# A change to a kernel

A Trainium2 kernel in Tile. Each change is traced through the code before it is run; then its result is given, and at the end why.

## The inputs

From the reference program:

~~~python
kernel_name = 'mk_recurrent_d1_jaxref_r8_1856e0'
~~~

The reference program's inputs, by name, type and shape:

~~~text
L0_attn_x: float32 [2, 1024, 512]
L0_attn_w_qkv: float32 [1536, 512]
L0_attn_b_qkv: float32 [1536]
L0_attn_w_out: float32 [512, 512]
L0_attn_b_out: float32 [512]
L0_ffn_w_gate: float32 [8, 170, 64]
L0_ffn_w_up: float32 [8, 170, 64]
L0_ffn_w_down: float32 [8, 64, 170]
~~~

## The kernel

This version passes the check below. Parts that the changes do not touch are left out, as marked.

~~~python
from contextlib import ExitStack
import numpy as np
import concourse.bass as bass
import concourse.tile as tile
from concourse import mybir
from concourse.masks import make_identity
from concourse._compat import with_exitstack
F32 = mybir.dt.float32
F32R = mybir.dt.float32r
BF16 = mybir.dt.bfloat16
AF = mybir.ActivationFunctionType
ALU = mybir.AluOpType
AX = mybir.AxisListType
PSUM = bass.MemoryType.PSUM
DRAM = bass.MemoryType.DRAM
P = 128
B, S, D = 2, 1024, 512
NT = B * S
H, HD = 32, 16
NG = H // 4
KD = D // P
C8, H8 = D // 8, 170
HID = 8 * H8
NM = (HID + P - 1) // P
EPS = 1e-5
BIG = 1e30
ROW_M, ROW_A = 16, 17
NR = 128
# ... lines 29 to 40 left out
    for (j, i, k), sign in s.items():
        assert (i, k) not in terms
# ... lines 43 to 45 left out
TERMS = octonion_terms()
@with_exitstack
def kernel_body(
# ... lines 49 to 55 left out
    bv: bass.AP,
    bo: bass.AP,
    wg: bass.AP,
    wu: bass.AP,
    wd: bass.AP,
    cmask: bass.AP,
    calibi: bass.AP,
    conehot: bass.AP,
    csel: bass.AP,
# ... lines 65 to 262 stand in the diff
    vp = ctx.enter_context(tc.tile_pool(name="vp", bufs=2))
# ... lines 264 to 276 stand in the diff
        for n in range(2):
            nc.sync.dma_start(
                out=t[:, n].rearrange("p k w h e -> p (k w h e)"), in_=wqk[2 * gp[1] + n]
            )
        wq_raw[gp] = t
    def compact_wq(gp):
        t = wq_raw.pop(gp)
        w = wqp.tile([P, KD, 2, P], F32, tag="wq", name=f"wq_{gp[0]}_{gp[1]}")
        for n in range(2):
            for k in range(KD):
                nc.gpsimd.tensor_copy(
                    w[:, k, :, n * 64 : (n + 1) * 64].rearrange("p w (h d) -> p w h d", d=HD),
# ... lines 289 to 298 stand in the diff
                out=bqk_sb[n * 64 + i * HD : n * 64 + (i + 1) * HD, :, :],
                in_=bqk[i * 32 : i * 32 + HD, :].rearrange(
# ... lines 301 to 314 stand in the diff
    nc.gpsimd.memset(mask16, 0.0)
    nc.gpsimd.affine_select(
        out=mask16,
        in_=mask16,
        pattern=[[1, P]],
        compare_op=ALU.is_ge,
        fill=-BIG,
# ... lines 322 to 344 stand in the diff
            if kt == 0 and c == 0:
                v = vp.tile([P, 8, 16 * VC + 16], F32, tag="v", name=f"v_{b}_{hh}")
                v_tiles[b, hh] = v
                nc.gpsimd.memset(v, 1.0)
            if c == 0:
                box[kt] = ps_m.tile([P, 512], F32, tag="m", name=f"pv_{b}_{hh}_{kt}")
            ps = box[kt]
            pe(
                nc.tensor.matmul(
                    ps[:, 0:256],
                    lhsT=xnT[:, c, b * S + kt * P : b * S + (kt + 1) * P],
                    rhs=wv_sb[:, c, hh * 256 : (hh + 1) * 256],
                    start=(c == 0),
                    stop=(c == KD - 1),
                )
            )
            if c == KD - 1:
                nc.vector.tensor_tensor(
                    v_tiles[b, hh][:, kt, 0 : 16 * VC].rearrange("p (h e) -> p h e", e=VC)[
                        :, :, 0:HD
                    ],
                    ps[:, 0:256].rearrange("p (h d) -> p h d", d=HD),
                    bv_sb[:, hh * 256 : (hh + 1) * 256].rearrange("p (h d) -> p h d", d=HD),
                    ALU.add,
                )
        return [
            (1024, lambda kt=kt, c=c: product(kt, c), "v" if c == KD - 1 else None)
            for kt in range(8)
            for c in range(KD)
        ]
    def qk_items(b, gp):
        box = {}
        def product(which, c, kt):
            if (which, c, kt) == (0, 0, 0):
                compact_wq((b, gp))
                parts[b, gp] = [
                    spill.tile([2, P, S], F32, tag=f"sp{w}", name=f"sp_{b}_{gp}_{w}")
                    for w in range(2)
                ]
                n = b * NP + gp + 1
                if n < B * NP:
                    load_wq((n // NP, n % NP))
            if kt == 0:
                box["ps"] = ps_m.tile([P, 512], F32, tag="m", name=f"pqk_{b}_{gp}_{which}_{c}")
            ps = box["ps"]
            pe(
                nc.tensor.matmul(
                    ps,
                    lhsT=wq_tiles[b, gp][:, kt, which, :],
                    rhs=xnT[:, kt, b * S + c * 512 : b * S + (c + 1) * 512],
                    start=(kt == 0),
                    stop=(kt == KD - 1),
                )
            )
            if kt < KD - 1:
                return
            bias = bqk_sb[:, which, gp : gp + 1]
            st = stg.tile([P, 2, 512], F32R, tag="st", name=f"st_{b}_{gp}_{which}_{c}")
            nc.scalar.activation(st[:, 0, :], ps, AF.Identity, bias=bias)
            nc.vector.scalar_tensor_tensor(
                st[:, 1, :], ps, bias, st[:, 0, :].bitcast(F32), ALU.add, ALU.subtract
            )
            nc.sync.dma_start(
                out=parts[b, gp][which][:, :, c * 512 : (c + 1) * 512].rearrange(
                    "l p n -> p l n"
                ),
                in_=st.bitcast(F32),
            )
        return [
            (2048, lambda w=w, c=c, kt=kt: product(w, c, kt), "qk" if kt == KD - 1 else None)
            for w in range(2)
            for c in range(2)
            for kt in range(KD)
        ]
    def heads(t, l, g, first, n):
        lo = (g % 2) * 64
        return t[l, lo : lo + 64, first : first + n].rearrange("(h d) n -> d h n", d=HD)
    def fill_k(b, g, half):
# ... lines 423 to 428 left out
        nc.sync.dma_start(
            out=k[64:66].bitcast(F32),
            in_=al_dram[:, 4 * g : 4 * g + 4, half * 512 : half * 512 + 512],
        )
    def fill_q(b, g, half):
        q = q_of(b, g, half)
        for r in range(4):
            nc.sync.dma_start(
                out=q[r * HD : (r + 1) * HD].bitcast(F32),
# ... lines 438 to 444 stand in the diff
                tiles["mx"] = wk.tile([P, 4, 4], F32, tag="mx", name=f"mx_{b}_{g}_{qc}")
                tiles["part"] = wk.tile([P, 16], F32, tag="part", name=f"mp_{b}_{g}_{qc}")
            t = 4 * qc + tl
            n = 512 if c < qc else (tl + 1) * P
            ps = ps_x.tile([P, 512], F32, tag="x", name=f"s1_{b}_{g}_{t}_{c}_{i}")
# ... lines 450 to 456 stand in the diff
                )
            )
            pm = tiles["part"][:, tl * 4 + i : tl * 4 + i + 1]
            if c < qc:
                nc.vector.tensor_reduce(pm, ps, AX.X, ALU.max)
                return
            scr = wk.tile([P, 512], F32, tag="scr", name=f"scr_{b}_{g}_{t}_{i}", bufs=1)
            nc.vector.tensor_tensor_reduce(
                out=scr[:, :n],
                in0=ps[:, :n],
                in1=mask[:, 512 - n : 512],
                scale=1.0,
# ... lines 469 to 485 left out
    def place_max(b, g, qc, tiles):
        q = q_of(b, g, qc)
        ps = ps_m.tile([P, 512], F32, tag="m", name=f"pm_{b}_{g}_{qc}")
        for tl in range(4):
            pe(
                nc.tensor.transpose(
                    ps[0:8, tl * P : (tl + 1) * P],
                    tiles["rm"][:, tl].rearrange("p h l -> p (h l)"),
                    ident,
                )
            )
# ... lines 497 to 503 stand in the diff
    p_tiles, po_tiles = {}, {}
    def width(qc, kt):
        return 512 - max(0, kt * P - qc * 512)
    def exp_step(b, g, qc, kt, i):
        q, k = q_of(b, g, qc), k_of(b, g, kt // 4)
        if i == 0:
            p_tiles[b, g, qc, kt] = pp.tile(
                [P, 4, 512], F32, tag="p", name=f"p_{b}_{g}_{qc}_{kt}"
            )
        w = width(qc, kt)
        ps = ps_e.tile([P, 512], F32, tag="e", name=f"s2_{b}_{g}_{qc}_{kt}_{i}")
# ... lines 515 to 526 left out
    def value_step(b, g, qc, kt):
        last = 4 * qc + 3
        if kt == 0:
            po_tiles[b, g, qc] = ps_o.tile([P, 512], F32, tag="po", name=f"po_{b}_{g}_{qc}")
        po = po_tiles[b, g, qc]
# ... lines 532 to 546 left out
            posb = wk.tile([P, 512], F32, tag="posb", name=f"posb_{b}_{g}_{qc}", bufs=1)
            nc.scalar.copy(posb, po)
            po_tiles[b, g, qc] = posb
    def normalise(b, g, qc):
        posb = po_tiles.pop((b, g, qc))
        o = op.tile([P, 4, 64], F32, tag="o", name=f"o_{b}_{g}_{qc}")
        pt = ps_m.tile([P, 4, 4, 32], F32, tag="m", name=f"pt_{b}_{g}_{qc}")
        for tl in range(4):
# ... lines 555 to 569 left out
        n = b * (S // P) + 4 * qc
        nc.sync.dma_start(
            out=att[n : n + 4, :, g * 64 : (g + 1) * 64].rearrange("t p n -> p t n"), in_=o
        )
    def out_items(b, qc):
        turned, fetched, box = {}, {}, {}
        def fetch(t):
            ot = wk.tile([P, D], F32, tag="ot", name=f"ot_{b}_{t}")
            nc.sync.dma_start(out=ot, in_=att[b * (S // P) + t])
            fetched[t] = ot
        def turn(t):
            ot = fetched.pop(t)
            pt = ps_m.tile([P, 512], F32, tag="m", name=f"pot_{b}_{t}")
            for c in range(KD):
                pe(
                    nc.tensor.transpose(
                        pt[:, c * P : (c + 1) * P],
                        ot[:, c * P : (c + 1) * P],
                        ident,
                    )
                )
            oT = wk.tile([P, KD, P], F32, tag="oT", name=f"oT_{b}_{t}")
            nc.scalar.copy(oT.rearrange("p c q -> p (c q)"), pt)
            turned[t] = oT
# ... lines 594 to 606 stand in the diff
                    lhsT=turned[t][:, c, :],
                    rhs=wo_sb[:, c, :],
                    start=(c == 0),
                    stop=(c == KD - 1),
                )
# ... lines 612 to 626 stand in the diff
            turn(t + 1)
# ... lines 628 to 641 stand in the diff
    exps = [(u, kt, i) for u in range(NU) for kt in range(4 * units[u][2] + 4) for i in range(4)]
    vals = [(u, kt) for u in range(NU) for kt in range(4 * units[u][2] + 4)]
    maxs, mtiles = [], []
    for u in range(NU):
        its, t = max_items(*units[u])
        mtiles.append(t)
        maxs += [(u, n, len(its), cost, emit) for n, (cost, emit) in enumerate(its)]
    size = [4 * (1280 + 2048 * qc) for _, _, qc in units]
    at = [sum(size[:u]) for u in range(NU + 1)]
# ... lines 651 to 657 stand in the diff
        for it in items:
            side.append((lo + (hi - lo) * done / total, ok, it))
            done += it[0]
# ... lines 661 to 695 stand in the diff
    for n in order:
        if n in seen:
            continue
        k = n
        while k > 0 and side[k - 1][2][2] is None:
            k -= 1
        while True:
            if k not in seen:
                seen.add(k)
                firsts.append(k)
            if side[k][2][2] is not None:
# ... lines 707 to 713 stand in the diff
    o_free = [0.0]
    p_ready, placed, fill_at = {}, {}, []
    link = [0.0]
    turns, norms = [], []
    HELD = 1e12
# ... lines 719 to 722 left out
    def run_act(t, cost):
        act[0] = max(act[0], t) + cost
        return act[0]
    def run_dve(t, cost):
        dve[0] = max(dve[0], t) + cost
        return dve[0]
    qk_done = []
    def try_fill():
# ... lines 731 to 744 stand in the diff
            pos = at[u] + sum(4 * width(units[u][2], k) for k in range(kt)) + i * width(
                units[u][2], kt
            )
        best = None
        def offer(ready, rank, go):
            nonlocal best
            start = max(ready, now[0])
            key = (start if start > now[0] + 60 else now[0], rank)
            if best is None or key < best[0]:
                best = (key, start, go)
        if turns:
            u, ready = turns[0]
            def go(u=u):
# ... lines 758 to 763 left out
        if norms:
            u, ready = norms[0]
            def go(u=u):
# ... lines 767 to 772 left out
        if V[0] < len(vals) and vals[V[0]] in p_ready:
            u, kt = vals[V[0]]
            def go(u=u, kt=kt):
# ... lines 776 to 778 left out
                if kt == 4 * units[u][2] + 3:
                    o_free[0] = run_act(now[0] + 100, 600)
                    norms.append((u, o_free[0] + 100))
# ... lines 782 to 784 left out
            offer(vready, 2, go)
        if S_[0] < len(side):
            due, ok, (cost, emit, kind) = side[S_[0]]
            if ok():
                def go(cost=cost, emit=emit, kind=kind):
# ... lines 790 to 795 stand in the diff
                        return
                    if kind == "v":
                        end = run_dve(now[0] + 100, 450)
                    elif kind == "qk":
                        end = run_dve(run_act(now[0] + 100, 700), 750)
                        done_qk[0] += 1
                        if done_qk[0] % 4 == 0:
                            qk_done.append(end + 4000)
                    elif kind == "t":
                        end = run_act(now[0] + 100, 600)
# ... lines 806 to 812 stand in the diff
            if fills[0] > 4 * g + 1 + 2 * units[u][2] and (n or u < 2 or u - 2 in placed):
                mpos = at[u] + (at[u + 1] - at[u]) * n / count
                def go(u=u, n=n, count=count, cost=cost, emit=emit):
                    emit()
                    M[0] += 1
                    now[0] += cost * 0.46
                    end = run_dve(now[0] + 100, cost * 1.1 + 190)
# ... lines 820 to 826 left out
        if E[0] < len(exps):
            u, kt, i = exps[E[0]]
            cell = E[0] // 4
            if u in placed and V[0] >= cell - 1:
                def go(u=u, kt=kt, i=i):
# ... lines 832 to 835 left out
                    now[0] += w * 0.46 + (100 if kt >= 4 * qc else 0)
                    end = run_act(now[0] + 100, w * 0.86 + 70)
                    take(e_free)[0] = end
# ... lines 839 to 847 stand in the diff
    pos = np.arange(1 - S, 1, dtype=np.float32)
    alibi = np.float32(4.0) * (slopes[:, None] * pos[None, :])
    onehot = np.zeros((H, NG, P), np.float32)
    for h in range(H):
        onehot[h, h // 4, 32 * (h % 4) + ROW_A] = 1.0
    mask = np.where(
# ... lines 854 to 866 left out
def _layout(i):
    a = {k: np.asarray(v) for k, v in i.items()}
    w, bias = a["L0_attn_w_qkv"], a["L0_attn_b_qkv"]
    wqk = np.zeros((NG, P, KD, 2, 4, 32), w.dtype)
# ... lines 871 to 888 left out
def kernel(**inputs):
# ... lines 890 to 893 left out
    for name, v in _layout(inputs).items():
        v = np.ascontiguousarray(v)
        arrays[f"in_{name}_dram"] = v
        args.append(
            nc.dram_tensor(
# ... lines 899 to 901 left out
    args.append(nc.dram_tensor("out_0_dram", (NT, D), F32, kind="ExternalOutput").ap())
# ... lines 903 to 906 left out
~~~

## The check

Each version is built for the chip and then run in the instruction-level simulator with its race detector on. The run must end, and the outputs must be finite and agree with the reference within bounds. A version can fail by a data race, a semaphore race, a deadlock, NaN or inf, wrong values, a read of memory that it has not written, or a refusal by the build. The simulator fills memory that was never written with NaN and refuses most reads of bytes that still belong to an earlier tile. Tile gives a tile its slot at its first write; tiles of one tag take their slots in the order in which the code first writes them, while other ready work may be reordered; a deadlock over slots is found when the kernel is built. The race detector takes semaphore waits and drains, with what follows from them, as order. Queue order serves between TensorE's matmuls and transposes, except in the row-tile case below; on another engine it does not order a compute instruction's write after an earlier compute instruction's read, whatever the distance. It also counts as data races, when nothing orders them, two engines on one PSUM bank and 32-partition quadrant, reads included; two matmuls from different row tiles of one tiling mode into one bank and quadrant; and two Pool instructions in which different Q7 cores both read or both write the same 16 partitions, the cores being counted from each operand's start partition. A wait on an engine's compute instruction covers its earlier compute instructions. Most reads of SBUF or PSUM bytes last written under another tensor's name are refused, padding included.

## Change 1, to the kernel above

~~~diff
--- before.py
+++ after.py
@@ -65,198 +65,12 @@
     out: bass.AP,
 ):
     nc = tc.nc
+    NP = NG // 2
+    VC = HD + 1
+    TT = NT // P
     const = ctx.enter_context(tc.tile_pool(name="const", bufs=1))
-    ident = const.tile([P, P], F32, name="ident")
-    make_identity(nc, ident)
-    eps = const.tile([P, 1], F32, name="eps")
-    nc.gpsimd.memset(eps, EPS)
-    xnT = const.tile([P, KD, NT], F32, name="xnT")
     dram = ctx.enter_context(tc.tile_pool(name="dram", bufs=1, space=DRAM))
-    gate = dram.tile([NT // P, P, D], F32, name="gate")
-    att = dram.tile([NT // P, P, D], F32, name="att")
-    with ExitStack() as ff:
-        wpool = ff.enter_context(tc.tile_pool(name="ffw", bufs=1))
-        mg = wpool.tile([P, KD, HID], F32R, name="mg")
-        mu = wpool.tile([P, KD, HID], F32R, name="mu")
-        md = wpool.tile([P, NM, D], F32R, name="md")
-        ones = wpool.tile([64, P], F32, name="ones")
-        nc.gpsimd.memset(ones, 1.0)
-        scale = {n: wpool.tile([P, 3], F32, name=f"sc_{n}") for n in "gud"}
-        copies = [0]
-        def signed_copy(dst, src, sign):
-            n = copies[0] % 4
-            copies[0] += 1
-            if n == 1:
-                nc.scalar.mul(dst, src, sign)
-            elif n == 3:
-                nc.gpsimd.tensor_scalar_mul(dst, src, sign)
-            else:
-                nc.vector.tensor_scalar_mul(dst, src, sign)
-        with tc.tile_pool(name="prep", bufs=2) as prep, tc.tile_pool(
-            name="xin", bufs=6
-        ) as xin, tc.tile_pool(name="nat", bufs=1) as natp, tc.tile_pool(
-            name="ps_tr", bufs=3, space=PSUM
-        ) as ps_tr, tc.tile_pool(name="ps_sum", bufs=2, space=PSUM) as ps_sum:
-            def load_weight(src, name):
-                w = prep.tile([P, HID], F32, tag="w", name=f"w_{name}", bufs=3)
-                nc.scalar.dma_start(out=w[0:64, :], in_=src)
-                nc.scalar.dma_start(out=w[64:128, :], in_=src)
-                return w
-            def ternary(w, name):
-                part = prep.tile([64, 1], F32, tag="part", name=f"part_{name}")
-                nc.vector.tensor_reduce(
-                    part, w[0:64, :], AX.X, ALU.add, apply_absolute_value=True
-                )
-                tot = ps_sum.tile([P, 1], F32, tag="tot", name=f"tot_{name}")
-                nc.tensor.matmul(tot, lhsT=ones, rhs=part, start=True, stop=True)
-                sc = scale[name]
-                n = 1.0 / (64 * HID)
-                nc.vector.tensor_scalar_mul(sc[:, 0:1], tot, n)
-                nc.vector.tensor_scalar_mul(sc[:, 1:2], sc[:, 0:1], 0.5)
-                nc.vector.tensor_scalar_mul(sc[:, 2:3], sc[:, 0:1], -0.5)
-                q = prep.tile([P, HID], F32, tag="q", name=f"q_{name}")
-                nc.vector.tensor_scalar(q, w, sc[:, 2:3], None, ALU.is_lt)
-                nc.vector.scalar_tensor_tensor(w, w, sc[:, 1:2], q, ALU.is_gt, ALU.subtract)
-            def expand_in(w, m):
-                for kt in range(KD):
-                    for k in range(8):
-                        for r in range(2):
-                            j, sign = TERMS[2 * kt + r, k]
-                            signed_copy(
-                                m[r * 64 : (r + 1) * 64, kt, k * H8 : (k + 1) * H8],
-                                w[r * 64 : (r + 1) * 64, j * H8 : (j + 1) * H8],
-                                sign,
-                            )
-            def expand_down(w):
-                nat = natp.tile([P, 4, HID], F32, name="nat")
-                for kp in range(4):
-                    for r in range(2):
-                        for i in range(8):
-                            j, sign = TERMS[i, 2 * kp + r]
-                            signed_copy(
-                                nat[r * 64 : (r + 1) * 64, kp, i * H8 : (i + 1) * H8],
-                                w[r * 64 : (r + 1) * 64, j * H8 : (j + 1) * H8],
-                                sign,
-                            )
-                for mt in range(NM):
-                    fs = min(P, HID - mt * P)
-                    pt = ps_tr.tile([P, 512], F32, tag="tr", name=f"ptd_{mt}")
-                    for kp in range(4):
-                        nc.tensor.transpose(
-                            pt[:fs, kp * P : (kp + 1) * P],
-                            nat[:, kp, mt * P : mt * P + fs],
-                            ident,
-                        )
-                    nc.scalar.copy(md[:fs, mt, :], pt[:fs, :])
-            def layer_norm(t):
-                xt = xin.tile([P, D], F32, tag="xt", name=f"xt_{t}")
-                nc.sync.dma_start(out=xt, in_=x[t * P : (t + 1) * P, :])
-                st = prep.tile([P, 6], F32, tag="st", name=f"st_{t}")
-                nc.vector.bn_stats(st, xt)
-                mv = prep.tile([P, 2], F32, tag="mv", name=f"mv_{t}")
-                nc.vector.bn_aggr(mv, st)
-                sd = prep.tile([P, 1], F32, tag="sd", name=f"sd_{t}")
-                nc.scalar.activation(sd, mv[:, 1:2], AF.Sqrt, bias=eps)
-                rs = prep.tile([P, 1], F32, tag="rs", name=f"rs_{t}")
-                nc.vector.reciprocal(rs, sd)
-                xn = xin.tile([P, D], F32, tag="xn", name=f"xn_{t}", bufs=3)
-                nc.vector.tensor_scalar(xn, xt, mv[:, 0:1], rs, ALU.subtract, ALU.mult)
-                pt = ps_tr.tile([P, KD, P], F32, tag="tr", name=f"ptx_{t}")
-                for c in range(KD):
-                    nc.tensor.transpose(pt[:, c, :], xn[:, c * P : (c + 1) * P], ident)
-                nc.scalar.copy(xnT[:, :, t * P : (t + 1) * P], pt)
-            al_dram = dram.tile([2, H, S], F32, name="al_dram")
-            al = natp.tile([H, S], F32, tag="al", name="al")
-            nc.scalar.dma_start(out=al, in_=calibi)
-            al2 = natp.tile([H, 2, S], F32R, tag="al2", name="al2")
-            nc.vector.tensor_copy(al2[:, 0, :], al)
-            nc.vector.tensor_tensor(al2[:, 1, :], al, al2[:, 0, :].bitcast(F32), ALU.subtract)
-            for n in range(2):
-                nc.sync.dma_start(out=al_dram[n], in_=al2[:, n, :].bitcast(F32))
-            wgt = load_weight(wg, "g")
-            wut = load_weight(wu, "u")
-            wdt = load_weight(wd, "d")
-            for t in range(4):
-                layer_norm(t)
-            ternary(wgt, "g")
-            ternary(wut, "u")
-            expand_in(wgt, mg)
-            expand_in(wut, mu)
-            for t in range(4, NT // P):
-                layer_norm(t)
-            ternary(wdt, "d")
-            expand_down(wdt)
-        with tc.tile_pool(name="xs", bufs=2) as xs, tc.tile_pool(
-            name="hid", bufs=3
-        ) as hid, tc.tile_pool(name="ps_g", bufs=2, space=PSUM) as ps_g, tc.tile_pool(
-            name="ps_u", bufs=2, space=PSUM
-        ) as ps_u, tc.tile_pool(name="ps_d", bufs=1, space=PSUM) as ps_d:
-            NB = NT // 512
-            halves, downs = {}, {}
-            def split(tb):
-                src = xnT[:, :, tb * 512 : (tb + 1) * 512]
-                xh = xs.tile([P, KD, 512], F32R, tag="xh", name=f"xh_{tb}")
-                xl = xs.tile([P, KD, 512], F32R, tag="xl", name=f"xl_{tb}")
-                nc.gpsimd.tensor_copy(xh, src)
-                nc.vector.tensor_tensor(xl, src, xh, ALU.subtract)
-                halves[tb] = (xh, xl)
-            def gate_up(tb, mt):
-                fs = min(P, HID - mt * P)
-                rows = slice(mt * P, mt * P + fs)
-                pg = ps_g.tile([P, 512], F32, tag="pg", name=f"pg_{tb}_{mt}")
-                pu = ps_u.tile([P, 512], F32, tag="pu", name=f"pu_{tb}_{mt}")
-                for ps, m in ((pg, mg), (pu, mu)):
-                    for kt in range(KD):
-                        for n, part in enumerate(halves[tb]):
-                            nc.tensor.matmul(
-                                ps[:fs, :],
-                                lhsT=m[:, kt, rows],
-                                rhs=part[:, kt, :],
-                                start=(kt == 0 and n == 0),
-                                stop=(kt == KD - 1 and n == 1),
-                            )
-                sg = hid.tile([P, 512], F32, tag="sg", name=f"sg_{tb}_{mt}")
-                nc.scalar.activation(sg[:fs, :], pg[:fs, :], AF.Silu, scale=scale["g"][:fs, 0:1])
-                h = hid.tile([P, 512], F32, tag="h", name=f"h_{tb}_{mt}")
-                nc.vector.scalar_tensor_tensor(
-                    h[:fs, :], pu[:fs, :], scale["u"][:fs, 0:1], sg[:fs, :], ALU.mult, ALU.mult
-                )
-                hh = hid.tile([P, 512], F32R, tag="hh", name=f"hh_{tb}_{mt}")
-                hl = hid.tile([P, 512], F32R, tag="hl", name=f"hl_{tb}_{mt}")
-                nc.scalar.copy(hh[:fs, :], h[:fs, :])
-                nc.gpsimd.tensor_tensor(hl[:fs, :], h[:fs, :], hh[:fs, :], ALU.subtract)
-                downs[tb, mt] = (hh, hl)
-            def down(tb, mt):
-                fs = min(P, HID - mt * P)
-                if mt == 0:
-                    downs[tb] = [
-                        ps_d.tile([P, 512], F32, tag=f"pd{st}", name=f"pd_{tb}_{st}")
-                        for st in range(4)
-                    ]
-                parts = downs.pop((tb, mt))
-                for st, pd in enumerate(downs[tb]):
-                    for n, part in enumerate(parts):
-                        nc.tensor.matmul(
-                            pd,
-                            lhsT=part[:fs, st * P : (st + 1) * P],
-                            rhs=md[:fs, mt, :],
-                            start=(mt == 0 and n == 0),
-                            stop=(mt == NM - 1 and n == 1),
-                        )
-                if mt == NM - 1:
-                    for st, pd in enumerate(downs[tb]):
-                        ga = hid.tile([P, 512], F32, tag="ga", name=f"ga_{tb}_{st}", bufs=2)
-                        nc.scalar.activation(ga, pd, AF.Silu, scale=scale["d"][:, 0:1])
-                        nc.sync.dma_start(out=gate[tb * 4 + st], in_=ga)
-            split(0)
-            work = [(tb, mt) for tb in range(NB) for mt in range(NM)]
-            for n, (tb, mt) in enumerate(work):
-                if mt == 4 and tb + 1 < NB:
-                    split(tb + 1)
-                gate_up(tb, mt)
-                if n:
-                    down(*work[n - 1])
-            down(*work[-1])
+    spill = ctx.enter_context(tc.tile_pool(name="spill", bufs=2, space=DRAM))
     aw = ctx.enter_context(tc.tile_pool(name="aw", bufs=1))
     wqp = ctx.enter_context(tc.tile_pool(name="wqp", bufs=1))
     stg = ctx.enter_context(tc.tile_pool(name="stg", bufs=2))
@@ -264,13 +78,21 @@
     pp = ctx.enter_context(tc.tile_pool(name="pp", bufs=2))
     op = ctx.enter_context(tc.tile_pool(name="op", bufs=2))
     wk = ctx.enter_context(tc.tile_pool(name="wk", bufs=2))
-    spill = ctx.enter_context(tc.tile_pool(name="spill", bufs=2, space=DRAM))
     ps_e = ctx.enter_context(tc.tile_pool(name="ps_e", bufs=3, space=PSUM))
     ps_x = ctx.enter_context(tc.tile_pool(name="ps_x", bufs=2, space=PSUM))
     ps_o = ctx.enter_context(tc.tile_pool(name="ps_o", bufs=1, space=PSUM))
     ps_m = ctx.enter_context(tc.tile_pool(name="ps_m", bufs=2, space=PSUM))
-    NP = NG // 2
-    VC = HD + 1
+    ident = const.tile([P, P], F32, name="ident")
+    make_identity(nc, ident)
+    eps = const.tile([P, 1], F32, name="eps")
+    nc.gpsimd.memset(eps, EPS)
+    ones = const.tile([64, P], F32, name="ones")
+    nc.gpsimd.memset(ones, 1.0)
+    xnT = const.tile([P, KD, NT], F32, name="xnT")
+    att = dram.tile([TT, P, D], F32, name="att")
+    proj = dram.tile([TT, P, D], F32, name="proj")
+    al_dram = dram.tile([2, H, S], F32, name="al_dram")
+    mw = dram.tile([NM, P, 12, P], F32, name="mw")
     wq_raw, wq_tiles = {}, {}
     def load_wq(gp):
         t = wqp.tile([P, 2, KD, 2, 4, 32], F32, tag="wqr", name=f"wqr_{gp[0]}_{gp[1]}")
@@ -289,10 +111,38 @@
                     t[:, n, k, :, :, 0:HD],
                 )
         wq_tiles[gp] = w
+    q_ring, k_ring = [], []
+    def add_ring(pool, qs, ks):
+        for n in range(qs):
+            q = pool.tile([P, 4, 512], F32R, name=f"q_stack{len(q_ring)}")
+            nc.gpsimd.memset(q[64:128].bitcast(F32), 0.0)
+            nc.gpsimd.memset(q[64:66].bitcast(F32), 1.0)
+            q_ring.append(q)
+        for n in range(ks):
+            k = pool.tile([P, 4, 512], F32R, name=f"k_stack{len(k_ring)}")
+            nc.gpsimd.memset(k[64:128].bitcast(F32), -1.0)
+            k_ring.append(k)
     wv_sb = aw.tile([P, KD, D], F32, name="wv_sb")
-    nc.scalar.dma_start(out=wv_sb, in_=wv.rearrange("(k p) n -> p k n", p=P))
-    load_wq((0, 0))
     bqk_sb = aw.tile([P, 2, NP], F32, name="bqk_sb")
+    bv_sb = aw.tile([P, D], F32, name="bv_sb")
+    mask = aw.tile([P, 512], F32, name="mask")
+    bo_sb = aw.tile([P, D], F32, name="bo_sb")
+    wo_sb = aw.tile([P, KD, D], F32, name="wo_sb")
+    scale = {n: aw.tile([P, 3], F32, name=f"sc_{n}") for n in "gud"}
+    early = ctx.enter_context(tc.tile_pool(name="early", bufs=1))
+    head = ExitStack()
+    tmp = head.enter_context(tc.tile_pool(name="tmp", bufs=2))
+    x_tiles = {}
+    def load_x(t, eng):
+        xt = tmp.tile([P, D], F32, tag="xt", name=f"xt_{t}", bufs=4)
+        eng.dma_start(out=xt, in_=x[t * P : (t + 1) * P, :])
+        x_tiles[t] = xt
+    for t in range(4):
+        load_x(t, nc.sync)
+    wqr = wqp.tile([P, 2, KD, 2, 4, 32], F32, tag="wqr", name="wqr_0_0")
+    for n in range(2):
+        nc.scalar.dma_start(out=wqr[:, n].rearrange("p k w h e -> p (k w h e)"), in_=wqk[n])
+    wq_raw[0, 0] = wqr
     for n in range(2):
         for i in range(4):
             nc.scalar.dma_start(
@@ -301,14 +151,23 @@
                     "d (w g n) -> d w g n", w=2, n=2
                 )[:, :, :, n],
             )
-    bv_sb = aw.tile([P, D], F32, name="bv_sb")
-    nc.sync.dma_start(out=bv_sb, in_=bv.partition_broadcast(P))
-    mask = aw.tile([P, 512], F32, name="mask")
+    nc.scalar.dma_start(out=wv_sb, in_=wv.rearrange("(k p) n -> p k n", p=P))
+    nc.scalar.dma_start(out=bv_sb, in_=bv.partition_broadcast(P))
     nc.scalar.dma_start(out=mask, in_=cmask)
-    bo_sb = aw.tile([P, D], F32, name="bo_sb")
-    nc.sync.dma_start(out=bo_sb, in_=bo.partition_broadcast(P))
-    wo_sb = aw.tile([P, KD, D], F32, name="wo_sb")
-    nc.scalar.dma_start(out=wo_sb, in_=wo.rearrange("(k p) n -> p k n", p=P))
+    xn_tiles = {}
+    def normal(t):
+        xt = x_tiles.pop(t)
+        st = wk.tile([P, 6], F32, tag="lst", name=f"lst_{t}")
+        nc.vector.bn_stats(st, xt)
+        mv = wk.tile([P, 2], F32, tag="mv", name=f"mv_{t}")
+        nc.vector.bn_aggr(mv, st)
+        sd = wk.tile([P, 1], F32, tag="sd", name=f"sd_{t}")
+        nc.scalar.activation(sd, mv[:, 1:2], AF.Sqrt, bias=eps)
+        rs = wk.tile([P, 1], F32, tag="rs", name=f"rs_{t}")
+        nc.vector.reciprocal(rs, sd)
+        xn = tmp.tile([P, D], F32, tag="xn", name=f"xn_{t}")
+        nc.vector.tensor_scalar(xn, xt, mv[:, 0:1], rs, ALU.subtract, ALU.mult)
+        xn_tiles[t] = xn
     ident16 = aw.tile([P, P], BF16, name="ident16")
     make_identity(nc, ident16)
     mask16 = aw.tile([P, P], BF16, name="mask16")
@@ -322,23 +181,116 @@
         base=0,
         channel_multiplier=-1,
     )
-    q_ring, k_ring = [], []
-    for n in range(4):
-        q = aw.tile([P, 4, 512], F32R, name=f"q_stack{n}")
-        nc.gpsimd.memset(q[64:128].bitcast(F32), 0.0)
-        nc.gpsimd.memset(q[64:66].bitcast(F32), 1.0)
-        q_ring.append(q)
-    for n in range(5):
-        k = aw.tile([P, 4, 512], F32R, name=f"k_stack{n}")
-        nc.gpsimd.memset(k[64:128].bitcast(F32), -1.0)
-        k_ring.append(k)
+    def pe(ins):
+        return tc.keep_in_program_order(ins)
+    assert all(j == i ^ k for (i, k), (j, _) in TERMS.items())
+    sgn = {n: const.tile([P, 4, 8], F32, name=f"sgn_{n}") for n in "id"}
+    for n, term in (("i", lambda r, c: TERMS[r, c][1]), ("d", lambda r, c: TERMS[c, r][1])):
+        nc.gpsimd.memset(sgn[n], 1.0)
+        for row in range(8):
+            for col in range(8):
+                if term(row, col) < 0:
+                    lo = (row % 2) * 64
+                    nc.gpsimd.memset(sgn[n][lo : lo + 64, row // 2, col : col + 1], -1.0)
+    w_tiles = {}
+    def load_weight(src, name):
+        w = tmp.tile([P, 8, H8], F32, tag="w", name=f"w_{name}")
+        nc.scalar.dma_start(out=w[0:64].rearrange("p j o -> p (j o)"), in_=src)
+        pairs = src.rearrange("p (j s o) -> p j s o", s=2, o=H8)
+        swapped = w[64:128].rearrange("p (j s) o -> p j s o", s=2)
+        for n in range(2):
+            nc.scalar.dma_start(out=swapped[:, :, n, :], in_=pairs[:, :, 1 - n, :])
+        w_tiles[name] = w
+    def ternary_sum(name):
+        w = w_tiles[name][0:64].rearrange("p j o -> p (j o)")
+        part = wk.tile([64, 1], F32, tag="wsum", name=f"wsum_{name}")
+        nc.vector.tensor_reduce(part, w, AX.X, ALU.add, apply_absolute_value=True)
+        w_tiles[name, "sum"] = part
+    def ternary_total(name):
+        tot = ps_m.tile([P, 512], F32, tag="m", name=f"tot_{name}")
+        part = w_tiles.pop((name, "sum"))
+        pe(nc.tensor.matmul(tot[:, 0:1], lhsT=ones, rhs=part, start=True, stop=True))
+        sc = scale[name]
+        n = 1.0 / (64 * HID)
+        nc.vector.tensor_scalar_mul(sc[:, 0:1], tot[:, 0:1], n)
+        nc.vector.tensor_scalar_mul(sc[:, 1:2], sc[:, 0:1], 0.5)
+        nc.vector.tensor_scalar_mul(sc[:, 2:3], sc[:, 0:1], -0.5)
+    def ternary_signs(name):
+        w = w_tiles[name].rearrange("p j o -> p (j o)")
+        sc = scale[name]
+        q = tmp.tile([P, HID], F32, tag="q", name=f"q_{name}", bufs=1)
+        nc.vector.tensor_scalar(q, w, sc[:, 2:3], None, ALU.is_lt)
+        nc.vector.scalar_tensor_tensor(w, w, sc[:, 1:2], q, ALU.is_gt, ALU.subtract)
+    def expand(name, kt, dtype):
+        w = w_tiles[name]
+        signs = sgn["d" if name == "d" else "i"]
+        m = tmp.tile([P, 8, H8], dtype, tag="m", name=f"m_{name}_{kt}")
+        def blocks(t):
+            return t.rearrange("p (a b c) o -> p a b c o", a=2, b=2)
+        for a in range(2):
+            for b in range(2):
+                nc.gpsimd.tensor_tensor(
+                    blocks(m)[:, a, b],
+                    blocks(w)[:, a ^ (kt // 2), b ^ (kt % 2)],
+                    signs[:, kt, 4 * a + 2 * b : 4 * a + 2 * b + 2]
+                    .rearrange("p (c o) -> p c o", o=1)
+                    .to_broadcast([P, 2, H8]),
+                    ALU.mult,
+                )
+        return m
+    def expand_in(name, kt):
+        m = expand(name, kt, F32R).rearrange("p k o -> p (k o)").bitcast(F32)
+        slot = kt + (4 if name == "u" else 0)
+        full = HID // P
+        nc.sync.dma_start(
+            out=mw[0:full, :, slot, :].rearrange("m p n -> p m n"),
+            in_=m[:, 0 : full * P].rearrange("p (m n) -> p m n", n=P),
+        )
+        nc.sync.dma_start(out=mw[full, :, slot, 0 : HID - full * P], in_=m[:, full * P : HID])
+    downs_box = {}
+    def expand_down(kp):
+        downs_box["nat"] = expand("d", kp, F32)
+    def turn_down(kp, first):
+        nat = downs_box["nat"].rearrange("p k o -> p (k o)")
+        last = min(first + 4, NM)
+        pt = ps_m.tile([P, 4, P], F32, tag="m", name=f"ptd_{kp}_{first}")
+        for mt in range(first, last):
+            fs = min(P, HID - mt * P)
+            pe(nc.tensor.transpose(pt[:fs, mt - first, :], nat[:, mt * P : mt * P + fs], ident))
+        md = tmp.tile([P, 4, P], F32R, tag="md", name=f"md_{kp}_{first}")
+        full = min(last, HID // P) - first
+        nc.scalar.copy(md[:, 0:full, :], pt[:, 0:full, :])
+        nc.sync.dma_start(
+            out=mw[first : first + full, :, 8 + kp, :].rearrange("m p n -> p m n"),
+            in_=md[:, 0:full, :].bitcast(F32),
+        )
+        if last == NM:
+            fs = HID - (NM - 1) * P
+            nc.scalar.copy(md[:fs, full, :], pt[:fs, full, :])
+            nc.sync.dma_start(out=mw[NM - 1, 0:fs, 8 + kp, :], in_=md[:fs, full, :].bitcast(F32))
+    def alibi_parts():
+        al = tmp.tile([P, HID], F32, tag="q", name="al", bufs=1)[0:H, 0:S]
+        nc.scalar.dma_start(out=al, in_=calibi)
+        for n in range(2):
+            part = tmp.tile([P, 8, H8], F32R, tag="m", name=f"al_{n}")
+            part = part.rearrange("p k o -> p (k o)")[0:H, 0:S]
+            if n == 0:
+                nc.vector.tensor_copy(part, al)
+                high = part
+            else:
+                nc.vector.tensor_tensor(part, al, high.bitcast(F32), ALU.subtract)
+            nc.sync.dma_start(out=al_dram[n], in_=part.bitcast(F32))
+    def norm_item(t):
+        pt = ps_m.tile([P, KD, P], F32, tag="m", name=f"ptx_{t}")
+        xn = xn_tiles.pop(t)
+        for c in range(KD):
+            pe(nc.tensor.transpose(pt[:, c, :], xn[:, c * P : (c + 1) * P], ident))
+        nc.scalar.copy(xnT[:, :, t * P : (t + 1) * P], pt)
     def q_of(b, g, half):
         return q_ring[(2 * (b * NG + g) + half) % 4]
     def k_of(b, g, half):
         return k_ring[(2 * (b * NG + g) + half) % 5]
     v_tiles, parts = {}, {}
-    def pe(ins):
-        return tc.keep_in_program_order(ins)
     def v_items(b, hh):
         box = {}
         def product(kt, c):
@@ -438,7 +390,6 @@
                 in_=heads(parts[b, g // 2][0], r // 2, g, half * 512, 512),
             )
     def max_items(b, g, qc):
-        q = q_of(b, g, qc)
         tiles = {}
         def step(tl, i, c):
             if (tl, i, c) == (0, 0, 0):
@@ -450,7 +401,7 @@
             pe(
                 nc.tensor.matmul(
                     ps[:, :n],
-                    lhsT=q[0 : NR - 2, i, tl * P : (tl + 1) * P],
+                    lhsT=q_of(b, g, qc)[0 : NR - 2, i, tl * P : (tl + 1) * P],
                     rhs=k_of(b, g, c)[0 : NR - 2, i, :n],
                     start=True,
                     stop=True,
@@ -497,7 +448,7 @@
         mr = wk.tile([8, 512], F32R, tag="mr", name=f"mr_{b}_{g}_{qc}")
         nc.scalar.copy(mr, ps[0:8, :])
         for i in range(4):
-            nc.scalar.dma_start(
+            nc.gpsimd.dma_start(
                 out=q[NR - 2 : NR, i, :].bitcast(F32),
                 in_=mr[2 * i : 2 * i + 2, :].bitcast(F32),
             )
@@ -594,13 +545,8 @@
         def product(t, c):
             n = b * (S // P) + t
             if c == 0:
-                xt = wk.tile([P, D], F32, tag="xr", name=f"xr_{n}", bufs=1)
-                nc.sync.dma_start(out=xt, in_=x[n * P : (n + 1) * P, :])
-                ga = wk.tile([P, D], F32, tag="ga", name=f"gi_{n}", bufs=1)
-                nc.sync.dma_start(out=ga, in_=gate[n])
-                ps = ps_m.tile([P, 512], F32, tag="m", name=f"pout_{n}")
-                box["now"] = (xt, ga, ps)
-            xt, ga, ps = box["now"]
+                box["now"] = ps_m.tile([P, 512], F32, tag="m", name=f"pout_{n}")
+            ps = box["now"]
             pe(
                 nc.tensor.matmul(
                     ps,
@@ -612,15 +558,12 @@
             )
             if c < KD - 1:
                 return
-            y = wk.tile([P, D], F32, tag="y", name=f"y_{n}", bufs=1)
+            y = wk.tile([P, D], F32, tag="y", name=f"y_{n}")
             nc.vector.tensor_tensor(y, ps, bo_sb, ALU.add)
-            nc.gpsimd.tensor_tensor(y, y, ga, ALU.mult)
-            nc.gpsimd.tensor_tensor(y, y, xt, ALU.add)
-            nc.sync.dma_start(out=out[n * P : (n + 1) * P, :], in_=y)
-        def begin(t):
-            fetch(t)
-            fetch(t + 1)
-            turn(t)
+            nc.sync.dma_start(out=proj[n], in_=y)
+        def first():
+            fetch(4 * qc)
+            fetch(4 * qc + 1)
         def go_on(t):
             if t % 4 < 2:
                 fetch(t + 2)
@@ -628,14 +571,14 @@
         items = []
         for t in range(4 * qc, 4 * qc + 4):
             if t % 4 == 0:
-                items.append((512, lambda t=t: begin(t), "t"))
+                items.append((512, lambda t=t: turn(t), "t"))
             if t % 4 < 3:
                 items.append((512, lambda t=t: go_on(t), "t"))
             for c in range(KD):
                 items.append(
                     (2048, lambda t=t, c=c: product(t, c), "out" if c == KD - 1 else None)
                 )
-        return items
+        return items, first
     units = [(b, g, qc) for b in range(B) for g in range(NG) for qc in range(2)]
     units[-2:] = units[:-3:-1]
     NU = len(units)
@@ -651,7 +594,7 @@
     at += [at[-1] + size[0], at[-1] + 2 * size[0]]
     side = []
     def add(items, first, last, ok):
-        first, last = max(first, -2), max(last, -1.7)
+        first, last = max(first, -1), max(last, -1)
         lo, hi = (at[u] if u >= 0 else int(u * size[1]) for u in (first, last))
         total = sum(it[0] for it in items)
         done = 0
@@ -661,35 +604,40 @@
     E, V, M = [0], [0], [0]
     stored = {}
     fills = [0]
+    fetches, fetched, last_outs = {}, {}, []
     def unit_of(lst, n):
         return lst[n][0] if n < len(lst) else NU
     for b in range(B):
         for hh in range(2):
             n = 2 * b + hh
             u = 8 * n
+            if n == 0:
+                continue
             add(
                 v_items(b, hh),
                 max(u - 7, -1),
                 u - 1,
                 lambda n=n: n < 2 or unit_of(vals, V[0]) >= 8 * (n - 1),
             )
-        for gp in range(NP):
+        for gp in range(1 - b, NP) if b == 0 else range(NP):
             n = b * NP + gp
             u = 4 * n
             add(
                 qk_items(b, gp),
-                u - 6 if n > 1 else n - 2,
-                u - 3 if n else -1.7,
+                u - 6 if n > 1 else -1,
+                u - 3,
                 lambda n=n: n < 2 or fills[0] >= 4 * (2 * n - 2),
             )
         for n, qc in enumerate((0, 1) if b + 1 < B else (1, 0)):
             u = (b + 1) * 2 * NG + n
             first, last = (u - 1, u) if b + 1 == B else (u + 3 + 4 * n, u + 9 + 4 * n)
+            its, fetch = out_items(b, qc)
+            fetches[b, NG - 1, qc] = fetch
             add(
-                out_items(b, qc),
+                its if (b, n) != (B - 1, 1) else last_outs.extend(its) or [],
                 first,
                 last,
-                lambda k=(b, NG - 1, qc): k in stored and stored[k] <= now[0],
+                lambda k=(b, NG - 1, qc): k in fetched and fetched[k] <= now[0],
             )
     order = sorted(range(len(side)), key=lambda n: side[n][0])
     firsts, seen = [], set()
@@ -707,7 +655,61 @@
                 break
             k += 1
     side = [side[n] for n in firsts]
+    lead_in = []
+    def quick(emit):
+        lead_in.append((-1, None, (0, emit, "none")))
+    def tokens(ts, load):
+        for t in ts:
+            if load:
+                quick(lambda t=t: load_x(t, nc.sync))
+        for t in ts:
+            quick(lambda t=t: normal(t))
+            lead_in.append((-1, None, (512, lambda t=t: norm_item(t), "t")))
+    qk = qk_items(0, 0)
+    vs = v_items(0, 0)
+    later = []
+    def put(items):
+        lead_in.extend((-1, None, it) for it in items)
+    tokens(range(4), False)
+    quick(lambda: [load_x(t, nc.sync) for t in range(4, 8)])
+    put(qk[0:4] + qk[8:12])
+    quick(alibi_parts)
+    tokens(range(4, 8), False)
+    put(qk[4:8] + qk[12:16])
+    quick(lambda: load_weight(wg, "g"))
+    quick(lambda: load_weight(wu, "u"))
+    put(vs[0:16])
+    quick(lambda: ternary_sum("g"))
+    put(vs[16:24])
+    lead_in.append((-1, None, (128, lambda: ternary_total("g"), "none")))
+    quick(lambda: ternary_signs("g"))
+    for kt in range(KD):
+        quick(lambda kt=kt: expand_in("g", kt))
+    put(vs[24:32])
+    quick(lambda: nc.scalar.dma_start(out=bo_sb, in_=bo.partition_broadcast(P)))
+    quick(lambda: nc.scalar.dma_start(out=wo_sb, in_=wo.rearrange("(k p) n -> p k n", p=P)))
+    tokens(range(8, 12), True)
+    quick(lambda: ternary_sum("u"))
+    lead_in.append((-1, None, (128, lambda: ternary_total("u"), "none")))
+    quick(lambda: ternary_signs("u"))
+    for kt in range(KD):
+        quick(lambda kt=kt: expand_in("u", kt))
+    quick(lambda: load_weight(wd, "d"))
+    tokens(range(12, 16), True)
+    quick(lambda: ternary_sum("d"))
+    lead_in.append((-1, None, (128, lambda: ternary_total("d"), "none")))
+    quick(lambda: ternary_signs("d"))
+    for kp in range(4):
+        quick(lambda kp=kp: expand_down(kp))
+        for first in range(0, NM, 4):
+            lead_in.append((-1, None, (512, lambda kp=kp, f=first: turn_down(kp, f), "t")))
+    def end_head():
+        head.close()
+        add_ring(ctx.enter_context(tc.tile_pool(name="late", bufs=1)), 2, 3)
+    quick(end_head)
+    side = [(d, ok or (lambda: True), it) for d, ok, it in lead_in + side]
     done_qk = [0]
+    add_ring(early, 2, 2)
     now = [0.0]
     act, dve = [0.0], [0.0]
     e_free, x_free, m_free = [0.0] * 3, [0.0] * 2, [0.0] * 2
@@ -731,14 +733,22 @@
         n, part = divmod(fills[0], 4)
         if n >= B * NG or len(qk_done) <= n // 2:
             return
+        if n == 1 and len(q_ring) < 4 or part == 2 and len(k_ring) < 2:
+            return
         if unit_of(exps, E[0]) < 2 * (n - 2) + (0, 1, 2, 2)[part]:
             return
         (fill_q if part % 2 else fill_k)(n // NG, n % NG, part // 2)
         fills[0] += 1
         link[0] = max(now[0], link[0], qk_done[n // 2]) + 4500
         fill_at.append(link[0] + 2500)
+    def try_fetch():
+        for k in fetches:
+            if k not in fetched and k in stored and stored[k] <= now[0]:
+                fetches[k]()
+                fetched[k] = now[0] + 6000
     while E[0] < len(exps) or V[0] < len(vals) or S_[0] < len(side) or norms:
         try_fill()
+        try_fetch()
         pos = at[NU + 1]
         if E[0] < len(exps):
             u, kt, i = exps[E[0]]
@@ -790,6 +800,8 @@
                     emit()
                     S_[0] += 1
                     now[0] += cost * 0.45
+                    if kind == "none":
+                        return
                     if HELD not in m_free:
                         take(m_free)[0] = HELD
                     if kind is None:
@@ -806,7 +818,8 @@
                     else:
                         end = run_dve(now[0] + 100, 700)
                     m_free[m_free.index(HELD)] = end
-                offer(0 if HELD in m_free else min(m_free), 3 if pos >= due else 6, go)
+                ready = 0 if HELD in m_free or not cost else min(m_free)
+                offer(ready, 3 if pos >= due else 6, go)
         if M[0] < len(maxs):
             u, n, count, cost, emit = maxs[M[0]]
             g = u // 2
@@ -839,9 +852,131 @@
                     if i == 3:
                         p_ready[u, kt] = end
                 offer(max(placed[u] if kt == 0 else 0, min(e_free)), 5, go)
-        assert best is not None
+        if best is None:
+            now[0] += 500
+            assert now[0] < 1e8
+            continue
         now[0] = max(now[0], best[1])
         best[2]()
+    wpool = [
+        wqp.tile([P, 12, P], F32R, tag="wqr", name="fw_0"),
+        vp.tile([P, 12, P], F32R, tag="v", name="fw_1"),
+        wv_sb,
+        k_ring[2],
+        k_ring[3],
+        k_ring[4],
+        q_ring[3],
+        k_ring[1],
+        q_ring[2],
+        k_ring[0],
+        vp.tile([P, 12, P], F32R, tag="v", name="fw_10"),
+    ]
+    fw = []
+    for mt in range(NM):
+        t = wpool[mt]
+        if mt == 2:
+            t = t.rearrange("p k n -> p (k n)")[:, 0 : 12 * P].bitcast(F32R)
+            t = t.rearrange("p (s n) -> p s n", n=P)
+        elif 2 < mt < 10:
+            t = t.rearrange("p h n -> p (h n)")[:, 0 : 12 * P]
+            t = t.rearrange("p (s n) -> p s n", n=P)
+        fw.append(t)
+    halves, downs = {}, {}
+    def split(tb):
+        src = xnT[:, :, tb * 512 : (tb + 1) * 512]
+        if tb % 2 == 0:
+            xh, xl = q_ring[0], q_ring[1]
+        else:
+            xh, xl = (
+                pp.tile([P, KD, 512], F32R, tag="p", name=f"{n}_{tb}") for n in ("xh", "xl")
+            )
+        nc.gpsimd.tensor_copy(xh, src)
+        nc.vector.tensor_tensor(xl, src, xh, ALU.subtract)
+        halves[tb] = (xh, xl)
+    def load_fw(mt):
+        fs = min(P, HID - mt * P)
+        nc.sync.dma_start(out=fw[mt][:, 0:8, 0:fs].bitcast(F32), in_=mw[mt, :, 0:8, 0:fs])
+        nc.sync.dma_start(out=fw[mt][:fs, 8:12, :].bitcast(F32), in_=mw[mt, 0:fs, 8:12, :])
+    def gate_up(tb, mt):
+        fs = min(P, HID - mt * P)
+        pg = ps_x.tile([P, 512], F32, tag="x", name=f"pg_{tb}_{mt}")
+        pu = ps_x.tile([P, 512], F32, tag="x", name=f"pu_{tb}_{mt}")
+        for n0, ps in ((0, pg), (4, pu)):
+            for kt in range(KD):
+                for n, part in enumerate(halves[tb]):
+                    pe(
+                        nc.tensor.matmul(
+                            ps[:fs, :],
+                            lhsT=fw[mt][:, n0 + kt, 0:fs],
+                            rhs=part[:, kt, :],
+                            start=(kt == 0 and n == 0),
+                            stop=(kt == KD - 1 and n == 1),
+                        )
+                    )
+        sg = wk.tile([P, 512], F32, tag="oT", name=f"sg_{tb}_{mt}")
+        nc.scalar.activation(sg[:fs, :], pg[:fs, :], AF.Silu, scale=scale["g"][:fs, 0:1])
+        h = wk.tile([P, 512], F32, tag="ot", name=f"h_{tb}_{mt}")
+        nc.vector.scalar_tensor_tensor(
+            h[:fs, :], pu[:fs, :], scale["u"][:fs, 0:1], sg[:fs, :], ALU.mult, ALU.mult
+        )
+        hs = stg.tile([P, 2, 512], F32R, tag="st", name=f"hs_{tb}_{mt}")
+        nc.scalar.copy(hs[:fs, 0, :], h[:fs, :])
+        nc.gpsimd.tensor_tensor(hs[:fs, 1, :], h[:fs, :], hs[:fs, 0, :], ALU.subtract)
+        downs[tb, mt] = hs
+    def down(tb, mt):
+        fs = min(P, HID - mt * P)
+        if mt == 0:
+            downs[tb] = [
+                (ps_o if st == 3 else ps_e).tile(
+                    [P, 512], F32, tag="po" if st == 3 else "e", name=f"pd_{tb}_{st}"
+                )
+                for st in range(4)
+            ]
+        hs = downs.pop((tb, mt))
+        for st, pd in enumerate(downs[tb]):
+            for n in range(2):
+                pe(
+                    nc.tensor.matmul(
+                        pd,
+                        lhsT=hs[:fs, n, st * P : (st + 1) * P],
+                        rhs=fw[mt][:fs, 8:12, :].rearrange("p s n -> p (s n)"),
+                        start=(mt == 0 and n == 0),
+                        stop=(mt == NM - 1 and n == 1),
+                    )
+                )
+        if mt < NM - 1:
+            return
+        for st, pd in enumerate(downs[tb]):
+            n = tb * 4 + st
+            s = wk.tile([P, D], F32, tag="scr", name=f"s_{n}", bufs=1)
+            nc.sync.dma_start(out=s, in_=proj[n])
+            xt = wk.tile([P, D], F32, tag="posb", name=f"xr_{n}", bufs=1)
+            nc.sync.dma_start(out=xt, in_=x[n * P : (n + 1) * P, :])
+            ga = wk.tile([P, D], F32, tag="mr", name=f"ga_{n}")
+            nc.scalar.activation(ga, pd, AF.Silu, scale=scale["d"][:, 0:1])
+            y = wk.tile([P, D], F32, tag="y", name=f"y2_{n}")
+            nc.vector.tensor_tensor(y, ga, s, ALU.mult)
+            nc.gpsimd.tensor_tensor(y, y, xt, ALU.add)
+            nc.sync.dma_start(out=out[n * P : (n + 1) * P, :], in_=y)
+    split(0)
+    for mt in range(NM):
+        load_fw(mt)
+    work = [(tb, mt) for tb in range(NT // 512) for mt in range(NM)]
+    for n, (tb, mt) in enumerate(work):
+        if mt == 4 and tb + 1 < NT // 512:
+            split(tb + 1)
+        gate_up(tb, mt)
+        if n:
+            down(*work[n - 1])
+        if n == 1 and (B - 1, NG - 1, 0) not in fetched:
+            fetches[B - 1, NG - 1, 0]()
+        if n >= 2:
+            while last_outs:
+                _, emit, kind = last_outs.pop(0)
+                emit()
+                if kind == "out":
+                    break
+    down(*work[-1])
 def _constants():
     m = np.arange(1, H + 1, dtype=np.float32) * np.float32(8 / H)
     slopes = (np.float32(1.0) / np.power(np.float32(2.0), m)).astype(np.float32)
~~~

### Trace

1. Hunks in order.
   - Header: the whole feed-forward block with its pools goes; `spill` moves up; `ones`, `proj`, `al_dram`, `mw` appear.
   - `add_ring`: the q/k stacks move to pools `early` (2+2) and `late` (2+3); `tmp` sits in `head`.
   - Setup: layer norm, ternary and expansion become lead-in items; `mw` in DRAM holds the expanded weights.
   - `max_items`: `q_of` is looked up late. `place_max`: its DMA moves to `nc.gpsimd`.
   - `out_items`: writes `proj`; the first two fetches become a function `first`, returned apart.
   - Scheduler: `try_fetch`, `fetches`, `fetched`, `last_outs`, idle stepping by 500.
   - Tail: feed-forward after attention, reusing tags `wqr`, `v`, `p`, `x`, `e`, `po`, `oT`, `ot`, `st`, `scr`, `posb`, `mr`, `y`, and the ring tiles.

2. Does SBUF still hold it? Bytes per partition:
   - const: 32768 + 512 + 512 + 32 + 256 = 34080.
   - aw: 8192·2 + 2048·3 + 256·2 + 32 + 96 = 23168.
   - early 32768; wqp 12288; stg 8192; vp 18432; pp 16384; op 2048.
   - wk, visible: 20480 for scr, posb and the pairs mr, ot, oT, y, plus about 0.6 KiB of small tiles.
   - tmp: 8192 + 10880 + 4096 + 5440 + 10880 + 4096 = 43584.

   This comes to about 212000 against 224 − 16 KiB, about 208 KiB, which is where the Trainium skill's SBUF page puts the usable space. `late` is 40960 and replaces `tmp`. Some wk tiles are in left-out lines, so the sum stays open by a few hundred bytes; what shows fits.

3. Is every byte of `mw` that is read also written? HID = 1360, NM = 11, full = 10, remainder 80. Slots 0–7 are written for m 0–9 in full, and for m = 10 in columns 0:80. `turn_down` covers first = 0, 4, 8 with full = 4, 4, 2, then `md[:fs, full, :]` with 80 rows for m = 10. `load_fw` reads `mw[mt, :, 0:8, 0:fs]` and `mw[mt, 0:fs, 8:12, :]`, exactly those regions.

4. Are the late rings created before use? `try_fill` returns when `n == 1 and len(q_ring) < 4 or part == 2 and len(k_ring) < 2`. Group 0 needs q 0, 1 and k 0, 1 only; group 1 waits for `end_head`. The late lookup in `max_items` fits that, since group 1 indexes q 2, 3.

5. PSUM: ps_e 3, ps_x 2, ps_o 1, ps_m 2 gives 8 banks. The tail takes three `e` slots and one `po` slot for `pd`, and two `x` slots for `pg` and `pu`. Eight banks stand.

6. Tag `ot` has two slots, since `wk` has bufs=2 and `ot = wk.tile([P, D], F32, tag="ot", ...)` overrides nothing. Formerly `begin(t)` issued fetch, fetch, turn as one item. Now `first` runs from `try_fetch` as soon as `stored[k] <= now[0]`, for every key, whatever other block is unfinished. Can two blocks interleave in the tag?

7. Batch 0. Keys (0,7,0) and (0,7,1) are units 14 and 15. Items of the first are due from u+3 = 19, those of the second from 24. Unit 15 has four heads of 1280+2048 columns, about 14 µs of ACT time in the model. Its store is thus modelled around unit 16 or 17. If the first block has not run by then, the tag order is a0, a1, b0, b1, a2, ...
   - a0 takes slot A, a1 slot B.
   - b0 gets A after turn(a0); b1 gets B after turn(a1).
   - a2, written in `go_on` by `fetch(t + 2)`, needs b0 or b1 released, which is turn(b0) or turn(b1).
   - Those are emitted after turn(a2), and `pe(...)` is `tc.keep_in_program_order`.
   - turn(a2) waits for a2. This is a cycle.

   Could rank 6 run the first block early enough? It may run ahead of its due place when TensorE is idle in the model, so this instance alone is probable rather than certain.

8. Batch 1, the end. `units[-2:] = units[:-3:-1]` makes unit 30 (1,7,1) and unit 31 (1,7,0). The items of (1,7,1) go to `side`; those of (1,7,0) go to `last_outs`, yet `fetches[b, NG - 1, qc] = fetch` registers both. Is (1,7,0) fetched inside the main loop?
   - Unit 31 costs about 4·1280·0.86 + 16·70 ≈ 5.5 µs after unit 30.
   - The side items of (1,7,1) wait for `fetched[k] <= now[0]`, which is its store plus 6000.
   - They then cost 16 products · 2048 · 0.45 plus turns, about 15.7 µs.
   - The loop runs while `S_[0] < len(side)` and calls `try_fetch()` each trip.

   The line that sets `stored` is left out. With any like offset for both units, the store of unit 31 falls about 6 to 7 µs after that of unit 30, well before the loop ends near 21 µs. So f0, f1 of (1,7,0) are fetched in the loop.

9. Two placements follow.
   - f0, f1 before a2 or a3: a later a-fetch needs turn(f0) or turn(f1), which `last_outs` emits long after. This is the cycle of step 7.
   - f0, f1 after a3: both `ot` slots belong to f0 and f1 when the tail begins.

10. Second placement traced. `gate_up(0,0)` writes `h = wk.tile([P, 512], F32, tag="ot", ...)`, third after f0, f1, so h00 waits for turn(f0). pu00 in an `x` slot is read by h00 and is not released. `gate_up(0,1)` on TensorE needs two `x` slots: pg00 frees through sg00, pu00 does not. Thus pu01 waits for h00. At n = 1 the guard `not in fetched` is false, so nothing is added; turn(f0) comes only at `if n >= 2`, after gate_up(0,1), down(0,0), gate_up(0,2) and down(0,1) in forced order. turn(f0) waits for pu01, pu01 for h00, h00 for turn(f0): a cycle.

11. Would the fallback order have been safe? With the fetch at n = 1, h00 and h01 precede f0 and f1, h02 waits for turn(f0), and turn(f0) waits only for down(0,1), which needs h01. That closes, but step 8 shows this branch is not taken.

12. Remaining places. `split(1)` takes two `p` slots free by then; tag `st` holds hs with down one step behind, so two slots suffice. `y` and `scr` cycle forward only. `proj[8..11]` is emitted by n = 5, before tb = 2 reads it.

13. Ranking: the slot cycle on `ot` is met when the kernel is built, before any simulated value. It exists in either placement of f0 and f1, with the batch-0 interleaving as a further instance. The space margin is the lesser risk. The version is expected to deadlock over slots.

Verdict before the run: it deadlocks (chance of passing: 12 in 100).

### Result

The version deadlocked.

~~~text
DeadlockException: Deadlock detected!
Tile ot_0_2_6047 (needed by I-6048, InstDMACopy from kernel.py::529) is waiting for a slot of tag 'ot' of pool 'wk' (bufs=2); all of that tag's slots are held by ot_0_4_5371, ot_0_5_5373.
Tile fw_1_9364 (needed by I-9370, InstDMACopy from kernel.py::898) is waiting for a slot of tag 'v' of pool 'vp' (bufs=2); all of that tag's slots are held by v_1_0_3294, v_1_1_5404.
If the tiles on a line above must be live at the same time, raise bufs= for their tag or give some of them another tag.
  line 1038, in kernel: with tile.TileContext(nc) as tc:
~~~

## Why change 1 failed

Another version passed the same check. Against the failing version:

~~~diff
--- before.py
+++ after.py
@@ -122,7 +122,7 @@
             k = pool.tile([P, 4, 512], F32R, name=f"k_stack{len(k_ring)}")
             nc.gpsimd.memset(k[64:128].bitcast(F32), -1.0)
             k_ring.append(k)
-    wv_sb = aw.tile([P, KD, D], F32, name="wv_sb")
+    wv_sb = wqp.tile([P, KD, D], F32, tag="wv", name="wv_sb")
     bqk_sb = aw.tile([P, 2, NP], F32, name="bqk_sb")
     bv_sb = aw.tile([P, D], F32, name="bv_sb")
     mask = aw.tile([P, 512], F32, name="mask")
@@ -530,6 +530,7 @@
             fetched[t] = ot
         def turn(t):
             ot = fetched.pop(t)
+            turned_out[0] += 1
             pt = ps_m.tile([P, 512], F32, tag="m", name=f"pot_{b}_{t}")
             for c in range(KD):
                 pe(
@@ -605,6 +606,7 @@
     stored = {}
     fills = [0]
     fetches, fetched, last_outs = {}, {}, []
+    turned_out = [0]
     def unit_of(lst, n):
         return lst[n][0] if n < len(lst) else NU
     for b in range(B):
@@ -742,8 +744,10 @@
         link[0] = max(now[0], link[0], qk_done[n // 2]) + 4500
         fill_at.append(link[0] + 2500)
     def try_fetch():
-        for k in fetches:
-            if k not in fetched and k in stored and stored[k] <= now[0]:
+        for n, k in enumerate(fetches):
+            if k in fetched or k not in stored or stored[k] > now[0]:
+                continue
+            if turned_out[0] == 4 * n:
                 fetches[k]()
                 fetched[k] = now[0] + 6000
     while E[0] < len(exps) or V[0] < len(vals) or S_[0] < len(side) or norms:
@@ -861,7 +865,7 @@
     wpool = [
         wqp.tile([P, 12, P], F32R, tag="wqr", name="fw_0"),
         vp.tile([P, 12, P], F32R, tag="v", name="fw_1"),
-        wv_sb,
+        wqp.tile([P, 12, P], F32R, tag="wv", name="fw_2"),
         k_ring[2],
         k_ring[3],
         k_ring[4],
@@ -874,10 +878,7 @@
     fw = []
     for mt in range(NM):
         t = wpool[mt]
-        if mt == 2:
-            t = t.rearrange("p k n -> p (k n)")[:, 0 : 12 * P].bitcast(F32R)
-            t = t.rearrange("p (s n) -> p s n", n=P)
-        elif 2 < mt < 10:
+        if 2 < mt < 10:
             t = t.rearrange("p h n -> p (h n)")[:, 0 : 12 * P]
             t = t.rearrange("p (s n) -> p s n", n=P)
         fw.append(t)
@@ -915,7 +916,7 @@
                     )
         sg = wk.tile([P, 512], F32, tag="oT", name=f"sg_{tb}_{mt}")
         nc.scalar.activation(sg[:fs, :], pg[:fs, :], AF.Silu, scale=scale["g"][:fs, 0:1])
-        h = wk.tile([P, 512], F32, tag="ot", name=f"h_{tb}_{mt}")
+        h = wk.tile([P, 512], F32, tag="y", name=f"h_{tb}_{mt}")
         nc.vector.scalar_tensor_tensor(
             h[:fs, :], pu[:fs, :], scale["u"][:fs, 0:1], sg[:fs, :], ALU.mult, ALU.mult
         )
~~~

The message names `ot_0_2` waiting while `ot_0_4` and `ot_0_5` hold both slots of tag `ot`. These are batch 0's first output block (tiles 0 to 3) and second block (4 to 7).

The change moves the two opening fetches of a block out of its first side item into `first`. `try_fetch` calls that as soon as `k in stored and stored[k] <= now[0]`, whatever block is unfinished. Here `ot_0_4` and `ot_0_5` were written in the code before `ot_0_2`, which `go_on` fetches. They took the slots that `ot_0_0` and `ot_0_1` gave up. Only `turn(4)` or `turn(5)` can free one, and each is kept by `pe` behind `turn(2)`, which needs `ot_0_2`. That closes the cycle.

The deciding rule is the stated one that tiles of one tag are first written in code order, with two slots from `bufs=2`; the message confirms the holders. In the earlier kernel, `begin(t)` put both fetches and the first turn in one item of the side queue.

The `fw_1` line is likely downstream: `v_1_0` and `v_1_1` stay live because batch 1's work never finishes.

The repair counts turns and opens block `n` only `if turned_out[0] == 4 * n`, a cure. Moving `h` to tag `y` takes away the `ot` cycle that step 10 expects in the tail (inferred, not run alone).

On a chip. The build stops while the instructions are being ordered, so no program exists and nothing reaches a chip.

The trace in hindsight. Step 7 decided it: its a2, b0 and b1 are `ot_0_2`, `ot_0_4` and `ot_0_5`, exactly the message's tiles. 

Step 7 left this instance "probable rather than certain", and step 13 set it as a further instance behind the tail; the message reports the batch-0 one. The printed lines did not fix the times, because the line that sets `stored` is left out. Step 8's "like offset for both units" is therefore a guess.

The tail cycle of steps 9 and 10 is not reported and not run. The passing version does not have it: `h` takes tag `y`, and (1,7,0) is opened only after 12 turns. Step 2's space doubt is settled by the passing version, which builds with the same tile sizes: `wv_sb` only moves from `aw` to `wqp`.

To carry over. When a prefetch is moved out of its item queue into a readiness test, list the tag's first writes in code order across neighbouring blocks. With two slots, check that no later block's pair can come before an earlier block's remaining fetches while the consumers stay in forced order.
